# A change to a kernel

A Trainium2 kernel in raw Bass. Each change is traced through the code before it is run; then its result is given, and at the end why.

## The inputs

From the reference program:

~~~python
kernel_name = 'mk_decoder_postln_d1_seqx_r4_2f5ab5'
~~~

The reference program's inputs, by name, type and shape:

~~~text
x: float32 [8, 256, 256]
ctx_1024: float32 [8, 256, 256]
L0_attn_Wq: float32 [256, 256]
L0_attn_Wk: float32 [256, 256]
L0_attn_Wv: float32 [256, 256]
L0_attn_Wf: float32 [256, 256]
L0_attn_g_norm_w: float32 [64]
L0_attn_Wo: float32 [256, 256]
L0_xattn_W_Q: float32 [16, 256, 16]
L0_xattn_W_K: float32 [16, 256, 16]
L0_xattn_W_V: float32 [16, 256, 16]
L0_xattn_g_w: float32 [256, 256]
L0_xattn_g_b: float32 [256]
L0_xattn_out_w: float32 [256, 256]
L0_xattn_out_b: float32 [256]
L0_ffn_w1: float32 [256, 1024]
L0_ffn_b1: float32 [1024]
L0_ffn_w2: float32 [1024, 256]
L0_ffn_b2: float32 [256]
~~~

## The kernel

This version passes the check below. Parts that the changes do not touch are left out, as marked.

~~~python
import numpy as np
import concourse.bass as bass
from concourse import mybir
from concourse.alu_op_type import AluOpType as ALU
F32 = mybir.dt.float32
ACT = mybir.ActivationFunctionType
AX = mybir.AxisListType
B, T, D = 8, 256, 256
P = 128
NC = T // P
KK = D // P
HA, MA = 4, 64
HB, EB = 16, 16
F = 1024
NF = F // P
TT = 512
# ... lines 17 to 19 left out
PACK = T * KK
def decoder_kernel(nc, x_tok, x_feat, c_feat, wq, wk, wv, wf, gcol, wo, rq, rk, rv, gw, gb, ow, ob,
                   w1, b1, w2, b2, ident, mask, decay_w, rope, parity, state_mask, out):
    def sb(name, shape):
        return nc.alloc_sbuf_tensor(name, shape, F32)
    def sem(name):
        return nc.alloc_semaphore(name)
    def halves(ap):
        return ap.rearrange("p (c d) -> p c d", c=NC)
    W2 = sb("W2", [P, NF, D])
    Wq, Wk, Wv, Wf = (W2[:, 2 * n:2 * n + 2, :] for n in range(4))
    Wo, Gcol = sb("Wo", [P, KK, D]), sb("Gcol", [P, 1])
    RQ, RK, RV, GW, OW = (sb(n, [P, KK, D]) for n in ("RQ", "RK", "RV", "GW", "OW"))
    GB, OB, B2 = sb("GB", [P, D]), sb("OB", [P, D]), sb("B2", [P, D])
    B1 = sb("B1", [P, NF])
    Ident = sb("Ident", [P, P])
    Mask = sb("Mask", [P, 2, P])
    DecayW = sb("DecayW", [P, 3, P])
    Rope = sb("Rope", [P, 4, NC, D])
    Parity = sb("Parity", [P, 2])
    StateMask = sb("StateMask", [P, KK, P])
# ... lines 41 to 50 stand in the diff
    Sm = sb("Sm", [P, 3, PACK])
    lg, pe_x, paT = sb("lg", [P, PACK]), sb("pe_x", [P, PACK]), sb("paT", [P, KK, NC, P])
    pa = pe_x
    mx, Zs, ms, zz, rn = (sb(n, [P, NC * HA]) for n in ("mx", "Zs", "ms", "zz", "rn"))
    PT = Sm
# ... lines 56 to 58 left out
    xres, yA, x1 = sb("xres", [P, NC, D]), sb("yA", [P, NC, D]), sb("x1", [P, NC, D])
    bnA, mvA, rsA = sb("bnA", [P, NC, 6]), sb("mvA", [P, NC, 2]), sb("rsA", [P, NC])
    cT = sb("cT", [P, KK, T])
    x1b, x1T = sb("x1b", [P, NC, D]), sb("x1T", [P, KK, NC, P])
    qc, qs, kc, ks = (sb(n, [P, PACK]) for n in ("qc", "qs", "kc", "ks"))
    qx, kx, vb = qc, kc, sb("vb", [P, D])
    Vp = sb("Vp", [P, NC * KK, HB // KK * (P + EB)])
    gz, gt = sb("gz", [P, PACK]), sb("gt", [P, PACK])
# ... lines 67 to 71 left out
    NR = 8
    RS = 3
    Sb = sb("Sb", [P, RS, PACK])
    rsq = gz
    rvar, rr = sb("rvar", [P, NC * HB]), sb("rr", [P, NC * HB])
    rnm, rgT = ks, qs.ap().rearrange("p (g c t) -> p g c t", g=KK, c=NC)
# ... lines 78 to 99 stand in the diff
    s_kbTp, s_kbT = sem("kbT_psum"), sem("kbT")
    s_Lp, s_lg, s_mx, s_lc, s_pe = sem("L_psum"), sem("logits"), sem("logit_max"), sem("logits_shifted"), sem("p_exp")
    s_Z, s_zz, s_pa, s_paTp, s_paT = sem("p_sum"), sem("p_sum_sq"), sem("p_decayed"), sem("paT_psum"), sem("paT")
    s_PTp, s_PT, s_Hvp, s_Hv = sem("PT_psum"), sem("PT_masked"), sem("Hv_psum"), sem("Hv")
    s_Op, s_osq, s_ms, s_rn0, s_rn, s_on = sem("O_psum"), sem("O_sq"), sem("O_ms"), sem("rn_var"), sem("rn"), sem("O_normed")
    s_onTp, s_onT, s_Yp, s_yA = sem("onT_psum"), sem("onT"), sem("Y_psum"), sem("yA")
    s_bnA, s_mvA, s_rsA, s_x1 = sem("bnA"), sem("mvA"), sem("rsA"), sem("x1")
    s_va, s_zz2 = sem("varA_eps"), sem("Z2_eps")
    s_x1b, s_x1Tp, s_x1T = sem("x1_plus_bias"), sem("x1T_psum"), sem("x1T")
    s_bqp, s_bkp, s_bvp, s_bgp = sem("bq_psum"), sem("bk_psum"), sem("bv_psum"), sem("bg_psum")
    s_qcs, s_kcs, s_qx, s_kx, s_vb = sem("q_rope_parts"), sem("k_rope_parts"), sem("q_roped"), sem("k_roped"), sem("bv")
    s_gz, s_gt, s_gate = sem("gate_z"), sem("gate_tanh"), sem("gate")
    s_qxTp, s_kxTp, s_qxT, s_qxP, s_kxT = sem("qxT_psum"), sem("kxT_psum"), sem("qxT"), sem("qxP"), sem("kxT")
    s_Stp, s_St = sem("state_psum"), sem("state")
    s_Sbp, s_Sb, s_ret = sem("ret_scores_psum"), sem("ret_scores"), sem("ret_group_summed")
    s_rsq, s_rvar, s_rr0, s_rr, s_rnm, s_rg = sem("ret_sq"), sem("ret_var"), sem("ret_var_eps"), sem("ret_rstd"), sem("ret_normed"), sem("ret_gated")
    s_rgTp, s_rgT, s_Y2p, s_yB = sem("rgT_psum"), sem("rgT"), sem("Y2_psum"), sem("yB")
    s_bnB, s_mvB, s_rsB, s_x2, s_x2k = sem("bnB"), sem("mvB"), sem("rsB"), sem("x2"), sem("x2_kept")
    s_vb2 = sem("varB_eps")
    s_x2Tp, s_x2T = sem("x2T_psum"), sem("x2T_kept")
    s_hp, s_h, s_hused = sem("h_psum"), sem("h_gelu"), sem("h_used")
    s_x2b, s_yFp, s_yF = sem("x2_plus_b2"), sem("yF_psum"), sem("yF")
    s_bnF, s_mvF, s_rsF, s_xo = sem("bnF"), sem("mvF"), sem("rsF"), sem("xo")
    s_vf = sem("varF_eps")
    def heads(ap, h):
        return ap.rearrange("p (g e) -> p g e", g=NC * h)
    def per_head(stat, h, e):
        return stat.unsqueeze(2).to_broadcast([P, NC * h, e])
    def after(eng, semaphore, count):
        if not isinstance(count, int) or count > 0:
            eng.wait_ge(semaphore, count)
    def quarters(ap, n):
        return ap.rearrange("p (h t) -> p h t", h=n)
    mask_two = Mask.ap().rearrange("p a t -> p (a t)").unsqueeze(1).to_broadcast([P, 2, 2 * P])
    causal_two = Mask[:, 0, :].unsqueeze(1).to_broadcast([P, 2, P])
    causal_four = Mask[:, 0, :].unsqueeze(1).to_broadcast([P, 4, P])
    def wide(b, c, hh):
        o = c * D + hh * MA
        return bank[b][:, o:o + P]
# ... lines 139 to 144 left out
    def swapped(ap):
        return ap.rearrange("p (n two) -> p n two", two=2)[:, :, ::-1]
    block = nc.Block()
# ... lines 148 to 216 stand in the diff
                mm(bank[0][:, 0:D], DecayW[:, 0, :], f_all[:, i, 0:D], start=True, stop=True)
                mm(bank[0][:, D:2 * D], DecayW[:, 0, :], f_all[:, i, D:2 * D], start=True, stop=True).then_inc(s_Ep, 1)
# ... lines 219 to 226 stand in the diff
                    for hh in range(2):
                        r = slice(64 * hh, 64 * hh + 64)
                        last = mm(bank[2 + hh][:, g * T:(g + 1) * T], kTs[r, g * T:g * T + P], qTs[r, g * T:(g + 1) * T],
                                  start=True, stop=True)
                last.then_inc(s_Sp, 1)
                pe.wait_ge(s_ek, i + 1)
                pe.wait_ge(s_ex01, i + 1)
                for g in range(KK):
                    for hh in range(2):
                        r = slice(64 * hh, 64 * hh + 64)
                        last = mm(bank[hh][:, g * P:(g + 1) * P], kTs[r, g * T + P:(g + 1) * T],
# ... lines 238 to 250 left out
            def a_logits(i):
                pe.wait_ge(s_kb, i + 1)
                pe.wait_ge(s_kb01, i + 1)
                for g in range(KK):
                    for hh in range(2):
                        m, m1 = slice(g * P, (g + 1) * P), slice(D + g * P, D + (g + 1) * P)
                        mm(wide(2 + g, 0, hh), Sm[:, hh, g * T:g * T + P], kb[:, m], start=True, stop=True, skip_group_check=True)
                        mm(wide(2 + g, 1, hh), Sm[:, hh, g * T + P:(g + 1) * T], kb01[:, m], start=True, stop=False, skip_group_check=True)
                        last = mm(wide(2 + g, 1, hh), Sm[:, 2, (2 * hh + g) * P:(2 * hh + g + 1) * P], kb[:, m1],
                                  start=False, stop=True, skip_group_check=True)
                last.then_inc(s_Lp, 1)
            def a_paT(i):
                transposes(bank[1], pa, s_pa, i + 1, s_paTp, chunk_major=False)
            def a_weights(i):
                pe.wait_ge(s_kbT, i + 1)
                pe.wait_ge(s_paT, i + 1)
                for g in range(KK):
                    for c in range(NC):
                        for hh in range(2):
                            r, o = slice(64 * hh, 64 * hh + 64), (2 * g + c) * P
                            last = mm(bank[2 + hh][:, o:o + P], kbT[r, g, c, :], paT[r, g, c, :], start=True, stop=True)
# ... lines 272 to 279 stand in the diff
                pe.wait_ge(s_PT, 2 * i + 2)
                pe.wait_ge(s_Hv, i + 1)
# ... lines 282 to 289 stand in the diff
            def project(dst, srcT, w, done):
                for c in range(NC):
                    for kk in range(KK):
                        last = mm(dst[:, c * D:(c + 1) * D], srcT[:, kk, c * P:(c + 1) * P] if len(srcT.shape) == 3
                                  else srcT[:, kk, c, :], w[:, kk, :], start=kk == 0, stop=kk == KK - 1)
                last.then_inc(done, 1)
            def a_onT(i):
                transposes(bank[2], on, s_on, 2 * i + 2, s_onTp, chunk_major=False)
            def a_project(i):
                pe.wait_ge(s_onT, i + 1)
# ... lines 300 to 308 stand in the diff
                project(bank[5], x1T, RQ, s_bqp)
                pe.wait_ge(s_kcs, i + 1)
                project(bank[6], x1T, GW, s_bgp)
            def b_v(i):
                after(pe, s_rnm, i)
                project(bank[7], cT, RV, s_bvp)
            def b_ropedT(i):
                pe.wait_ge(s_gz, i + 1)
                transposes(bank[6], kx, s_kx, i + 1, s_kxTp)
                transposes(bank[5], qx, s_qx, i + 1, s_qxTp)
            def b_state(i):
                pe.wait_ge(s_vb, i + 1)
                for g in range(KK):
                    last = mm(bank[7][:, g * P:(g + 1) * P], kx[:, g * P:(g + 1) * P], vb[:, g * P:(g + 1) * P],
                              start=True, stop=True)
                last.then_inc(s_Stp, 1)
            def b_scores(i, n):
                c, j = n // 4, n % 4
                r = slice(32 * j, 32 * j + 32)
                if n == 0:
                    pe.wait_ge(s_kxT, i + 1)
                    pe.wait_ge(s_qxP, i + 1)
                    after(pe, s_x2T, i)
                if n >= RS:
                    pe.wait_ge(s_Sb, NR * i + n - RS + 1)
                for g in range(KK):
                    last = mm(bank[4 + n % RS][:, g * T:(g + 1) * T], kxT[r, g, c, :], qxP[r, g, c, :, :], start=True, stop=True)
                last.then_inc(s_Sbp, 1)
            def b_sum(i, n):
                c, j = n // 4, n % 4
                pe.wait_ge(s_Sb, NR * i + n + 1)
                if n == 0:
                    pe.wait_ge(s_St, i + 1)
                    for g in range(KK):
                        mm(bank[7][:, D + g * P:D + (g + 1) * P], qxT[:, g, :], St[:, g, :], start=g == 0, stop=False,
                           skip_group_check=True)
                for g in range(KK):
                    for par in range(2):
                        h = 2 * j + par
                        last = mm(bank[7][:, c * D + g * P:c * D + (g + 1) * P],
                                  Sb[:, n % RS, (2 * g + par) * P:(2 * g + par + 1) * P],
# ... lines 350 to 363 stand in the diff
                if c is not None:
                    b_rgT(c)
                if b is not None:
# ... lines 367 to 371 left out
                    a_kbT(a)
                if b is not None:
                    b_qg(b)
# ... lines 375 to 431 stand in the diff
                        last = mm(bank[f % 4][:, rr2 * T:(rr2 + 1) * T], W1[:, kk, f * P:(f + 1) * P],
                                  x2T_all[:, 2 * n + rr2, kk * T:(kk + 1) * T], start=kk == 0 and rr2 == 0, stop=kk == KK - 1,
                                  skip_group_check=True)
                last.then_inc(s_hp, 1)
            def ffn_down(n, f):
                pe.wait_ge(s_h, NF * n + f + 1)
                if f == 0:
                    after(pe, s_yF, 4 * n)
                for t in range(4):
                    last = mm(bank[4 + t // 2][:, (t % 2) * D:(t % 2 + 1) * D], hT[:, f, t * P:(t + 1) * P], W2[:, f, :],
# ... lines 442 to 445 left out
            def ffn(n):
                for f in range(3):
                    ffn_up(n, f)
                for f in range(NF):
                    if f + 3 < NF:
                        if f + 3 >= 4:
                            pe.wait_ge(s_h, NF * n + f)
# ... lines 453 to 455 left out
            with pe.Fori(1, NT) as n:
                ffn(n)
# ... lines 458 to 480 stand in the diff
                evacuate0(j, 0)
                evacuate0(j, 1)
# ... lines 483 to 494 stand in the diff
                activation(ex[:], f_all[:, i, :], ACT.Exp, scale=0.125).then_inc(s_ex, 1)
                act.wait_ge(s_Ep, i + 1)
                after(act, s_pa, i)
                activation(eq.ap().rearrange("p (g c x) -> p c g x", g=KK, c=NC),
                           bank[0].ap().rearrange("p (c g x) -> p c g x", g=KK, c=NC), ACT.Exp).then_inc(s_eq, 1)
                activation(ek[:], bank[0][:], ACT.Exp, scale=-1.0).then_inc(s_ek, 1)
# ... lines 501 to 506 left out
            def a_exp(i):
                act.wait_ge(s_lc, i + 1)
                after(act, s_onTp, i)
                activation(pe_x[:], lg[:], ACT.Exp, scale=1.0 / 32.0).then_inc(s_pe, 1)
            def a_state(i):
                act.wait_ge(s_Hvp, i + 1)
                after(act, s_Op, i)
                for hh in range(2):
                    r = slice(64 * hh, 64 * hh + 64)
                    last = activation(Hv[r, :].rearrange("p (g m) -> p g m", g=KK)[:, :, 64 * hh:64 * hh + 64],
                                      bank[0][r, 0:D].rearrange("p (g m) -> p g m", g=KK)[:, :, 64 * hh:64 * hh + 64], ACT.Copy)
                last.then_inc(s_Hv, 1)
# ... lines 519 to 526 left out
            def a_onT(i):
                act.wait_ge(s_onTp, i + 1)
                after(act, s_Yp, i)
                activation(onT.ap().rearrange("p g c t -> p (g c t)"), bank[2][:], ACT.Copy).then_inc(s_onT, 1)
# ... lines 531 to 544 left out
            def b_kxT(i):
                act.wait_ge(s_kxTp, i + 1)
                activation(kxT.ap().rearrange("p g c t -> p (g c t)"), bank[6][:], ACT.Copy).then_inc(s_kxT, 1)
            def b_qxT(i):
                act.wait_ge(s_qxTp, i + 1)
                qp = bank[5].ap().rearrange("p (g c t) -> p (g c) t", g=KK, c=NC)
                for par in range(2):
                    activation(qxP[:, :, :, par, :].rearrange("p g c t -> p (g c) t"), qp, ACT.Copy,
                               scale=Parity[:, par:par + 1])
                activation(qxT[:], bank[5].ap().rearrange("p (g c t) -> p g c t", g=KK, c=NC)[:, :, 1, :],
                           ACT.Copy).then_inc(s_qxP, 1)
            def b_square(i):
                act.wait_ge(s_ret, NR * (i + 1))
                act.wait_ge(s_gate, i + 1)
                activation(rsq[:], bank[7][:], ACT.Square).then_inc(s_rsq, 1)
            def b_rgT(i):
                act.wait_ge(s_rgTp, i + 1)
                act.wait_ge(s_qx, i + 1)
                activation(qs[:], bank[4][:], ACT.Copy).then_inc(s_rgT, 1)
# ... lines 564 to 570 stand in the diff
                    b_rgT(c)
                if b is not None:
                    b_x1T(b)
                if a is not None:
# ... lines 575 to 605 stand in the diff
                    act.wait_ge(s_hp, NF * n + f + 1)
                    after(act, s_hused, NF * n)
                    activation(hT[:, f, :], bank[f % 4][:], ACT.Gelu, bias=B1[:, f:f + 1]).then_inc(s_h, 1)
            ffn(0)
            with act.Fori(1, NT) as n:
                ffn(n)
        @block.vector
        def _(dve):
            v = nc.vector
            def evacuate0(j, r):
# ... lines 616 to 625 stand in the diff
            evacuate0(0, 1)
# ... lines 627 to 632 stand in the diff
                dve.wait_ge(s_y, counts * (i + 1))
                for c in range(tiles):
# ... lines 635 to 639 left out
            def layer_norm_apply(i, y, mv, rs, s_rs, tiles, dst, s_dst):
# ... lines 641 to 668 left out
            def a_sum(i):
                dve.wait_ge(s_pe, i + 1)
                after(dve, s_zz, i)
                v.tensor_reduce(Zs[:], heads(pe_x[:], HA), AX.X, ALU.add).then_inc(s_Z, 1)
                dve.wait_ge(s_Z, i + 1)
                v.scalar_tensor_tensor(pa[:], eq[:], BIG, pe_x[:], ALU.min, ALU.mult).then_inc(s_pa, 1)
            def a_weights(i):
                for hh in range(2):
                    dve.wait_ge(s_PTp, i + 1)
                    v.tensor_tensor(quarters(PT[:, hh, :], 4), quarters(bank[2 + hh][:], 4), causal_four, ALU.mult).then_inc(s_PT, 1)
            def a_norm(i):
# ... lines 680 to 685 stand in the diff
                    v.tensor_tensor(packed(on[:, g * D:(g + 1) * D]), used(g),
                                    rn[:, 4 * g:4 * g + 4].unsqueeze(2).to_broadcast([P, 4, MA]), ALU.mult).then_inc(s_on, 1)
            def a_residual(i):
                dve.wait_ge(s_Yp, i + 1)
                dve.wait_ge(s_xres, 16 * (i + 1))
                v.tensor_tensor(yA.ap().rearrange("p c d -> p (c d)"), xres.ap().rearrange("p c d -> p (c d)"), bank[3][:],
                                ALU.add).then_inc(s_yA, 1)
                layer_norm_stats(i, yA, bnA, mvA, s_yA, s_bnA, s_mvA, NC)
            def a_x1(i):
                after(dve, s_x1b, i)
                layer_norm_apply(i, yA, mvA, rsA, s_rsA, NC, x1, s_x1)
# ... lines 697 to 714 left out
            def b_mask(i, n):
                dve.wait_ge(s_Sbp, NR * i + n + 1)
                if n >= RS:
                    dve.wait_ge(s_ret, NR * i + n - RS + 1)
                v.tensor_tensor(quarters(Sb[:, n % RS, :], 4), quarters(bank[4 + n % RS][:], 4), causal_four, ALU.mult).then_inc(s_Sb, 1)
# ... lines 720 to 723 left out
            def b_gated(i):
                dve.wait_ge(s_rr, i + 1)
                dve.wait_ge(s_kx, i + 1)
                v.tensor_tensor(heads(rnm[:], HB), heads(bank[7][:], HB), per_head(rr[:], HB, EB), ALU.mult).then_inc(s_rnm, 1)
                dve.wait_ge(s_rnm, i + 1)
                v.tensor_tensor(rg[:], rnm[:], gate[:], ALU.mult).then_inc(s_rg, 1)
            def b_residual(i):
                dve.wait_ge(s_Y2p, i + 1)
                dve.wait_ge(s_x1b, i + 1)
                v.tensor_tensor(yB.ap().rearrange("p c d -> p (c d)"), x1b.ap().rearrange("p c d -> p (c d)"), bank[4][:],
                                ALU.add).then_inc(s_yB, 1)
                layer_norm_stats(i, yB, bnB, mvB, s_yB, s_bnB, s_mvB, NC)
            def b_x2(i):
# ... lines 737 to 743 stand in the diff
                if b is not None:
                    b_rope(b, 6, s_bkp, kc, ks, 1, s_kcs, s_kxTp, s_Stp, s_rgTp)
                if c is not None:
                    b_residual(c)
                if b is not None:
                    b_rope(b, 5, s_bqp, qc, qs, 0, s_qcs, s_qxTp, s_Y2p)
                    b_gate(b)
                if c is not None:
                    b_x2(c)
                if b is not None:
                    b_gate2(b)
                if a is not None:
                    a_softmax(a)
# ... lines 757 to 780 stand in the diff
            v.tensor_reduce(RVmean[:], rv_heads, AX.X, ALU.add).then_inc(s_rvm, 1)
            dve.wait_ge(s_rvm, 1)
            v.tensor_scalar(RVmean[:], RVmean[:], 1.0 / EB, None, ALU.mult).then_inc(s_rvm, 1)
# ... lines 784 to 795 stand in the diff
                dve.wait_ge(s_hused, NF * (n + 1))
                for t in range(4):
                    v.tensor_tensor(yF[:, t, :], x2b[:, t, :], bank[4 + t // 2][:, (t % 2) * D:(t % 2 + 1) * D], ALU.add)\
                        .then_inc(s_yF, 1)
                after(dve, s_out, 16 * n)
                layer_norm_stats(n, yF, bnF, mvF, s_yF, s_bnF, s_mvF, 4, counts=4)
                layer_norm_apply(n, yF, mvF, rsF, s_rsF, 4, xo, s_xo)
            ffn(0)
            with dve.Fori(1, NT) as n:
                ffn(n)
        @block.gpsimd
        def _(pool):
            g = nc.gpsimd
            def rstd(dst, var, eps, n, s_mid, s_done, i):
# ... lines 810 to 819 stand in the diff
                pool.wait_ge(s_ex01, i + 1)
                pool.wait_ge(s_sg, i + 1)
                after(pool, s_Hvp, i)
                g.tensor_tensor(kb01[:], ex01[:], ex[:, 0:D], ALU.mult).then_inc(s_kb01, 1)
            def a_decayed(i):
                pool.wait_ge(s_Z, i + 1)
                g.tensor_tensor(zz[:], Zs[:], Zs[:], ALU.mult).then_inc(s_zz, 1)
            def a_norm(i):
                pool.wait_ge(s_zz, i + 1)
                g.tensor_tensor(zz[:], zz[:], EpsA[:].to_broadcast([P, NC * HA]), ALU.mult).then_inc(s_zz2, 1)
# ... lines 830 to 835 left out
            def a_rstd(i):
                pool.wait_ge(s_mvA, NC * (i + 1))
                after(pool, s_x1, NC * i)
                rstd(rsA[:], mvA[:, :, 1], Eps, NC, s_va, s_rsA, i)
# ... lines 840 to 843 left out
            def b_rope_k(i):
                pool.wait_ge(s_kcs, i + 1)
                g.tensor_tensor(kx[:], kc[:], ks[:], ALU.add).then_inc(s_kx, 1)
            def b_rope_q(i):
                pool.wait_ge(s_qcs, i + 1)
                g.tensor_tensor(qx[:], qc[:], qs[:], ALU.add).then_inc(s_qx, 1)
            def b_norm(i):
                pool.wait_ge(s_rvar, i + 1)
                after(pool, s_rnm, i)
                rstd(rr[:], rvar[:], EpsB, NC * HB, s_rr0, s_rr, i)
            def b_rstd(i):
                pool.wait_ge(s_mvB, NC * (i + 1))
                after(pool, s_x2, NC * i)
# ... lines 857 to 863 stand in the diff
                    b_rope_k(b)
                if c is not None:
                    b_rstd(c)
                if b is not None:
                    b_rope_q(b)
                    b_bias(b)
# ... lines 870 to 889 stand in the diff
                after(pool, s_yF, 4 * n)
                for r in range(2):
                    last = g.tensor_tensor(x2b[:, 2 * r:2 * r + 2, :], halves(x2_all[:, 2 * n + r, :]), both_chunks(B2[:]), ALU.add)
                last.then_inc(s_x2b, 1)
                pool.wait_ge(s_mvF, 4 * (n + 1))
                after(pool, s_xo, 4 * n)
                rstd(rsF[:], mvF[:, :, 1], Eps, 4, s_vf, s_rsF, n)
            ffn(0)
            with pool.Fori(1, NT) as n:
                ffn(n)
def shape_constants():
    s = np.arange(P)
    causal = (s[:, None] <= s[None, :]).astype(np.float32)
    mask = np.stack([causal, np.ones((P, P), np.float32)], axis=1)
    mid = P // 2 - 1
    src, tok = s[:, None], s[None, :]
# ... lines 906 to 908 left out
    decay_w = np.stack([own, later, nxt], axis=1) / np.float32(8.0)
# ... lines 910 to 912 left out
    scale = np.power(base[None, :], power, dtype=f32)
# ... lines 914 to 925 left out
    rope = np.stack(tables, axis=1).astype(f32)
    parity = np.stack([(s // EB) % 2 == 0, (s // EB) % 2 == 1], axis=1).astype(f32)
    head = s // EB
    state_mask = np.zeros((P, KK, P), f32)
    for g in range(KK):
        state_mask[:, g, :] = (head[:, None] == head[None, :]) * (gam.astype(np.float64)[g * 8 + head] ** P)[:, None]
    return dict(ident=np.eye(P, dtype=f32), mask=mask, decay_w=decay_w.astype(f32), rope=rope,
                parity=parity, state_mask=state_mask)
# ... lines 934 to 949 left out
        x_tok=tokens(x), x_feat=features(x), c_feat=features(ctx_1024),
        wq=weight(L0_attn_Wq), wk=weight(L0_attn_Wk), wv=weight(L0_attn_Wv), wf=weight(L0_attn_Wf),
        gcol=np.concatenate([L0_attn_g_norm_w] * 2)[:, None], wo=weight(L0_attn_Wo),
        rq=head_weight(L0_xattn_W_Q), rk=head_weight(L0_xattn_W_K), rv=head_weight(L0_xattn_W_V),
        gw=weight(L0_xattn_g_w.transpose(1, 0)), gb=row(L0_xattn_g_b),
        ow=weight(L0_xattn_out_w.transpose(1, 0)), ob=row(L0_xattn_out_b),
        w1=weight(L0_ffn_w1), b1=L0_ffn_b1.reshape(NF, P).transpose(1, 0), w2=weight(L0_ffn_w2), b2=row(L0_ffn_b2),
# ... lines 957 to 968 left out
~~~

## The check

Each version is built for the chip and then run in the instruction-level simulator with its race detector on. The run must end, and the outputs must be finite and agree with the reference within bounds. A version can fail by a data race, a semaphore race, a deadlock, NaN or inf, wrong values, a read of memory that it has not written, or a refusal by the build. The simulator fills memory that was never written with NaN and refuses most reads of bytes that still belong to an earlier tile. The race detector takes semaphore waits and drains, with what follows from them, as order. Queue order serves between TensorE's matmuls and transposes, except in the row-tile case below; on another engine it does not order a compute instruction's write after an earlier compute instruction's read, whatever the distance. It also counts as data races, when nothing orders them, two engines on one PSUM bank and 32-partition quadrant, reads included; two matmuls from different row tiles of one tiling mode into one bank and quadrant; and two Pool instructions in which different Q7 cores both read or both write the same 16 partitions, the cores being counted from each operand's start partition. A wait on an engine's compute instruction covers its earlier compute instructions. Most reads of SBUF or PSUM bytes last written under another tensor's name are refused, padding included.

## Change 1, to the kernel above

~~~diff
--- before.py
+++ after.py
@@ -41,10 +41,10 @@
     Half = sb("Half", [P, NC * HB])
     One, Eps, EpsA, EpsB = (sb(n, [P, 1]) for n in ("One", "Eps", "EpsA", "EpsB"))
     RVmean = sb("RVmean", [P, KK * HB])
-    qT_all, kT_all = sb("qT_all", [P, B, PACK]), sb("kT_all", [P, B, PACK])
-    v_all, e_all, f_all = sb("v_all", [P, B, PACK]), sb("e_all", [P, B, PACK]), sb("f_all", [P, B, PACK])
+    e_all, f_all = sb("e_all", [P, B, PACK]), sb("f_all", [P, B, PACK])
     x2_all, x2T_all = e_all, f_all
-    kTs, qTs = sb("kTs", [P, PACK]), sb("qTs", [P, PACK])
+    xTp, thq, thk = sb("xTp", [P, KK, T]), sb("thq", [P, PACK]), sb("thk", [P, PACK])
+    kTs, qTs, vs = sb("kTs", [P, PACK]), sb("qTs", [P, PACK]), sb("vs", [P, PACK])
     eq, ek, ex = sb("eq", [P, PACK]), sb("ek", [P, PACK]), sb("ex", [P, PACK])
     ex01, kb01 = sb("ex01", [P, D]), sb("kb01", [P, D])
     kb, kbT = sb("kb", [P, PACK]), sb("kbT", [P, KK, NC, P])
@@ -78,22 +78,22 @@
     rg = rnm
     yB, x2 = x1b, sb("x2", [P, NC, D])
     xT = [halves(qc[:]), halves(qs[:])]
-    thq, thk, az = (Sb[:, 0, :], Sb[:, 1, :]), (Sb[:, 2, :], gz[:]), (kc[:], ks[:])
+    az = kc[:], ks[:]
     bnB, mvB, rsB = sb("bnB", [P, NC, 6]), sb("mvB", [P, NC, 2]), sb("rsB", [P, NC])
-    W1 = v_all[:, 0:4, :].rearrange("p (k a) b -> p k (a b)", k=KK)
-    hT = qT_all
-    x2b, yF, xo = (kT_all[:, 2 * n:2 * n + 2, :].rearrange("p a (b d) -> p (a b) d", d=D) for n in range(3))
+    W1, hT = sb("W1", [P, KK, F]), sb("hT", [P, NF, TT])
+    x2b, yF, xo = (sb(n, [P, 4, D]) for n in ("x2b", "yF", "xo"))
     bnF, mvF, rsF = sb("bnF", [P, 4, 6]), sb("mvF", [P, 4, 2]), sb("rsF", [P, 4])
     bank = [nc.alloc_psum_tensor(f"bank{n}", [P, 512], F32) for n in range(8)]
-    s_w_loop0, s_w_a, s_w_b, s_w_f = sem("w_loop0"), sem("w_a"), sem("w_b"), sem("w_f")
+    s_w_loop0, s_w_qkv, s_w_a, s_w_b, s_w_f = sem("w_loop0"), sem("w_qkv"), sem("w_a"), sem("w_b"), sem("w_f")
     s_xT = [sem("xT_even"), sem("xT_odd")]
+    s_xTp = sem("xTp_in")
     s_xres, s_cT, s_out = sem("xres_in"), sem("cT_in"), sem("out_stored")
     s_half, s_wo, s_ow, s_rvm, s_rv = sem("half"), sem("wo_scaled"), sem("ow_halved"), sem("rv_mean"), sem("rv_centred")
     s_Vp0 = sem("value_windows_cleared")
     s_qp, s_kp, s_vp, s_zp = sem("q_psum"), sem("k_psum"), sem("v_psum"), sem("z_psum")
     s_thq, s_thk, s_v, s_az, s_e = sem("q_tanh"), sem("k_tanh"), sem("v_kept"), sem("z_abs"), sem("z_exp")
     s_q, s_k, s_mz, s_ln, s_f = sem("q_kept"), sem("k_kept"), sem("z_min"), sem("z_ln"), sem("f_kept")
-    s_kTs, s_qTs, s_ex, s_sg = sem("kT_copied"), sem("qT_copied"), sem("gate_exp"), sem("slot_gain")
+    s_ex, s_sg = sem("gate_exp"), sem("slot_gain")
     s_Ep, s_E01p, s_eq, s_ek, s_ex01 = sem("E_psum"), sem("E01_psum"), sem("e_query"), sem("e_key"), sem("e_next")
     s_kb, s_kb01 = sem("key_gain"), sem("key_gain_next")
     s_Sp, s_Sm = sem("S_psum"), sem("S_masked")
@@ -148,69 +148,73 @@
     with block:
         @block.sync
         def _(sp):
-            for w, src in ((Wf, wf), (Wv, wv), (Wq, wq), (Wk, wk)):
-                sp.dma_start(w, src).then_inc(s_w_loop0, 16)
+            sp.dma_start(Wf, wf).then_inc(s_w_loop0, 16)
             def load_xT(j, r):
                 if not isinstance(j, int):
-                    sp.wait_ge(s_kp, 2 * j + r - 1)
-                sp.dma_start(xT[r], x_feat[2 * j + r]).then_inc(s_xT[r], 16)
+                    sp.wait_ge(s_zp, 2 * j + r - 1)
+                sp.dma_start(xT[r][:], x_feat[2 * j + r]).then_inc(s_xT[r], 16)
             load_xT(0, 0)
             load_xT(0, 1)
-            for w, src in ((DecayW, decay_w), (Ident, ident), (Mask, mask), (Wo, wo), (Gcol, gcol)):
-                sp.dma_start(w[:], src).then_inc(s_w_a, 16)
+            sp.dma_start(xTp[:], x_feat[0]).then_inc(s_xTp, 16)
+            for w, src in ((Wv, wv), (Wq, wq), (Wk, wk)):
+                sp.dma_start(w, src).then_inc(s_w_qkv, 16)
             with sp.Fori(1, B // 2) as j:
                 load_xT(j, 0)
                 load_xT(j, 1)
-            for w, src in ((RQ, rq), (RK, rk), (RV, rv), (GW, gw), (OW, ow), (GB, gb), (OB, ob),
-                           (Rope, rope), (Parity, parity), (StateMask, state_mask)):
-                sp.dma_start(w[:], src).then_inc(s_w_b, 16)
             sp.dma_start(xres[:], x_tok[0]).then_inc(s_xres, 16)
             sp.dma_start(cT[:], c_feat[0]).then_inc(s_cT, 16)
+            sp.wait_ge(s_kp, 1)
+            sp.dma_start(xTp[:], x_feat[1]).then_inc(s_xTp, 16)
+            def load_rows(i):
+                sp.wait_ge(s_kp, i)
+                sp.dma_start(xTp[:], x_feat[i]).then_inc(s_xTp, 16)
+                sp.wait_ge(s_yA, i - 1)
+                sp.dma_start(xres[:], x_tok[i - 1]).then_inc(s_xres, 16)
+                sp.wait_ge(s_bvp, i - 1)
+                sp.dma_start(cT[:], c_feat[i - 1]).then_inc(s_cT, 16)
+            with sp.Fori(2, B) as i:
+                load_rows(i)
+            sp.wait_ge(s_yA, B - 1)
+            sp.dma_start(xres[:], x_tok[B - 1]).then_inc(s_xres, 16)
+            sp.wait_ge(s_bvp, B - 1)
+            sp.dma_start(cT[:], c_feat[B - 1]).then_inc(s_cT, 16)
             sp.wait_ge(s_kp, B)
-            for w, src in ((B1, b1), (W2, w2), (B2, b2)):
-                sp.dma_start(w[:], src).then_inc(s_w_f, 16)
-            with sp.Fori(1, B) as i:
-                sp.wait_ge(s_yA, i)
-                sp.dma_start(xres[:], x_tok[i]).then_inc(s_xres, 16)
-                sp.wait_ge(s_bvp, i)
-                sp.dma_start(cT[:], c_feat[i]).then_inc(s_cT, 16)
-            sp.wait_ge(s_Op, 4)
-            sp.dma_start(W1, w1).then_inc(s_w_f, 16)
+            sp.dma_start(W2[:], w2).then_inc(s_w_f, 16)
             with sp.Fori(0, NT) as n:
                 sp.wait_ge(s_xo, 4 * n + 4)
-                sp.dma_start(out[n], xo).then_inc(s_out, 16)
+                sp.dma_start(out[n], xo[:]).then_inc(s_out, 16)
             sp.wait_ge(s_out, 16 * NT)
         @block.tensor
         def _(pe):
             mm, tr = nc.tensor.matmul, nc.tensor.transpose
-            def project0(j, r):
+            def forget0(j, r):
                 n = 2 * j + r
                 pe.wait_ge(s_xT[r], 16 * (j + 1))
                 if not isinstance(j, int):
                     pe.wait_ge(s_mz, n - 1)
-                    pe.wait_ge(s_e, n - 1)
-                for w, o, consumer, s in ((Wf, 3, None, s_zp), (Wv, 2, s_v, s_vp)):
-                    if consumer is not None and not isinstance(j, int):
-                        pe.wait_ge(consumer, n - 1)
-                    for c in range(NC):
-                        for kk in range(KK):
-                            last = mm(bank[4 * r + o][:, c * D:(c + 1) * D], xT[r][:, kk, c * P:(c + 1) * P], w[:, kk, :],
-                                      start=kk == 0, stop=kk == KK - 1)
-                    last.then_inc(s, 1)
-                for w, o, consumer, s in ((Wq, 0, s_q, s_qp), (Wk, 1, s_k, s_kp)):
-                    if not isinstance(j, int):
-                        pe.wait_ge(consumer, n - 1)
-                    for g in range(KK):
-                        for kk in range(KK):
-                            last = mm(bank[4 * r + o][:, g * T:(g + 1) * T], w[:, kk, g * P:(g + 1) * P], xT[r][:, kk, :],
-                                      start=kk == 0, stop=kk == KK - 1)
-                    last.then_inc(s, 1)
-            pe.wait_ge(s_w_loop0, 64)
-            project0(0, 0)
-            project0(0, 1)
+                    pe.wait_ge(s_az, n - 1)
+                for c in range(NC):
+                    for kk in range(KK):
+                        last = mm(bank[4 * r + 3][:, c * D:(c + 1) * D], xT[r][:, kk, c * P:(c + 1) * P], Wf[:, kk, :],
+                                  start=kk == 0, stop=kk == KK - 1)
+                last.then_inc(s_zp, 1)
+            pe.wait_ge(s_w_loop0, 16)
+            forget0(0, 0)
+            forget0(0, 1)
             with pe.Fori(1, B // 2) as j:
-                project0(j, 0)
-                project0(j, 1)
+                forget0(j, 0)
+                forget0(j, 1)
+            def p_v(i):
+                pe.wait_ge(s_xTp, 16 * (i + 1))
+                after(pe, s_Sb, NR * (i - 2) + 6)
+                project(bank[6], xTp, Wv, s_vp)
+            def p_qk(i, b, w, done, n):
+                after(pe, s_Sb, NR * (i - 2) + n)
+                for g in range(KK):
+                    for kk in range(KK):
+                        last = mm(bank[b][:, g * T:(g + 1) * T], w[:, kk, g * P:(g + 1) * P], xTp[:, kk, :],
+                                  start=kk == 0, stop=kk == KK - 1)
+                last.then_inc(done, 1)
             def a_decay(i):
                 pe.wait_ge(s_f, i + 1)
                 after(pe, s_on, 2 * i)
@@ -219,8 +223,8 @@
                 mm(bank[1][:, 0:D], DecayW[:, 1, :], f_all[:, i, 0:D], start=True, stop=False)
                 mm(bank[1][:, 0:D], DecayW[:, 2, :], f_all[:, i, D:2 * D], start=False, stop=True).then_inc(s_E01p, 1)
             def a_scores(i):
-                pe.wait_ge(s_kTs, i + 1)
-                pe.wait_ge(s_qTs, i + 1)
+                pe.wait_ge(s_k, i + 1)
+                pe.wait_ge(s_q, i + 1)
                 after(pe, s_onT, i)
                 after(pe, s_yA, i)
                 for g in range(KK):
@@ -272,8 +276,9 @@
                 last.then_inc(s_PTp, 1)
             def a_state(i):
                 pe.wait_ge(s_kbT, i + 1)
-                for g in range(KK):
-                    last = mm(bank[0][:, g * P:(g + 1) * P], kb01[:, g * P:(g + 1) * P], v_all[:, i, g * P:(g + 1) * P],
+                pe.wait_ge(s_v, i + 1)
+                for g in range(KK):
+                    last = mm(bank[0][:, g * P:(g + 1) * P], kb01[:, g * P:(g + 1) * P], vs[:, g * P:(g + 1) * P],
                               start=True, stop=True)
                 last.then_inc(s_Hvp, 1)
             def a_out(i):
@@ -282,8 +287,8 @@
                 for g in range(KK):
                     for hh in range(2):
                         m, m1 = slice(g * P, (g + 1) * P), slice(D + g * P, D + (g + 1) * P)
-                        mm(wide(g, 0, hh), PT[:, hh, 2 * g * P:(2 * g + 1) * P], v_all[:, i, m], start=True, stop=True, skip_group_check=True)
-                        mm(wide(g, 1, hh), PT[:, hh, (2 * g + 1) * P:(2 * g + 2) * P], v_all[:, i, m1],
+                        mm(wide(g, 0, hh), PT[:, hh, 2 * g * P:(2 * g + 1) * P], vs[:, m], start=True, stop=True, skip_group_check=True)
+                        mm(wide(g, 1, hh), PT[:, hh, (2 * g + 1) * P:(2 * g + 2) * P], vs[:, m1],
                            start=True, stop=False, skip_group_check=True)
                         last = mm(wide(g, 1, hh), paT[:, g, 1, :], Hv[:, m], start=False, stop=True, skip_group_check=True)
                 last.then_inc(s_Op, 1)
@@ -300,9 +305,10 @@
                 project(bank[3], onT, Wo, s_Yp)
             def b_k(i):
                 pe.wait_ge(s_cT, 16 * (i + 1))
-                after(pe, s_Sb, NR * i)
+                after(pe, s_v, i + 2)
                 project(bank[6], cT, RK, s_bkp)
             def b_x1T(i):
+                after(pe, s_k, i + 2)
                 transposes(bank[5], x1.ap().rearrange("p c d -> p (c d)"), s_x1, NC * (i + 1), s_x1Tp)
             def b_qg(i):
                 pe.wait_ge(s_x1T, i + 1)
@@ -350,14 +356,14 @@
                                   Vp[:, c * KK + g, h * P:(h + 1) * P], start=False, stop=True, skip_group_check=True)
                 last.then_inc(s_ret, 1)
             def b_rgT(i):
-                pe.wait_ge(s_Sb, NR * (i + 1))
+                after(pe, s_q, i + 3)
                 transposes(bank[4], rg, s_rg, i + 1, s_rgTp)
             def b_project(i):
                 pe.wait_ge(s_rgT, i + 1)
                 project(bank[4], rgT, OW, s_Y2p)
             def b_x2T(i):
                 transposes(bank[4], x2.ap().rearrange("p c d -> p (c d)"), s_x2, NC * (i + 1), s_x2Tp)
-            def step(a, b, c):
+            def step(p, a, b, c):
                 if a is not None:
                     a_decay(a)
                     a_scores(a)
@@ -375,57 +381,66 @@
                 if a is not None:
                     a_logits(a)
                 if b is not None:
+                    b_ropedT(b)
                     b_v(b)
                 if c is not None:
                     b_x2T(c)
-                if b is not None:
-                    b_ropedT(b)
+                if a is not None:
+                    a_state(a)
+                if b is not None:
                     b_state(b)
                     for n in range(RS):
                         b_scores(b, n)
                 if a is not None:
                     a_paT(a)
-                    a_state(a)
-                if b is not None:
-                    for n in range(2):
-                        b_sum(b, n)
-                        b_scores(b, n + RS)
+                if b is not None:
+                    b_sum(b, 0)
+                    b_scores(b, 3)
                 if a is not None:
                     a_weights(a)
                 if b is not None:
-                    for n in range(2, 4):
-                        b_sum(b, n)
-                        b_scores(b, n + RS)
+                    b_sum(b, 1)
+                    b_scores(b, 4)
+                    b_sum(b, 2)
                 if a is not None:
                     a_out(a)
                 if b is not None:
+                    b_scores(b, 5)
+                    b_sum(b, 3)
+                    b_scores(b, 6)
                     b_sum(b, 4)
                     b_scores(b, 7)
                     b_sum(b, 5)
+                if p is not None:
+                    p_v(p)
+                if a is not None:
+                    a_onT(a)
+                if b is not None:
                     b_sum(b, 6)
-                if a is not None:
-                    a_onT(a)
+                if p is not None:
+                    p_qk(p, 4, Wq, s_qp, 7)
+                if a is not None:
+                    a_project(a)
                 if b is not None:
                     b_sum(b, 7)
-                if a is not None:
-                    a_project(a)
+                if p is not None:
+                    p_qk(p, 5, Wk, s_kp, 8)
             pe.wait_ge(s_w_a, 5 * 16)
-            pe.wait_ge(s_v, B)
+            pe.wait_ge(s_az, B)
             pe.wait_ge(s_mz, B)
-            pe.wait_ge(s_e, B)
-            pe.wait_ge(s_q, B)
-            pe.wait_ge(s_k, B)
+            pe.wait_ge(s_w_qkv, 3 * 16)
+            step(0, None, None, None)
             pe.wait_ge(s_wo, 1)
-            step(0, None, None)
+            step(1, 0, None, None)
             pe.wait_ge(s_w_b, 10 * 16)
             pe.wait_ge(s_rv, 1)
             pe.wait_ge(s_ow, 1)
-            step(1, 0, None)
-            step(2, 1, 0)
+            step(2, 1, 0, None)
             with pe.Fori(3, B) as i:
-                step(i, i - 1, i - 2)
-            step(None, B - 1, B - 2)
-            step(None, None, B - 1)
+                step(i, i - 1, i - 2, i - 3)
+            step(None, B - 1, B - 2, B - 3)
+            step(None, None, B - 1, B - 2)
+            step(None, None, None, B - 1)
             def ffn_up(n, f):
                 for kk in range(KK):
                     for rr2 in range(2):
@@ -458,23 +473,22 @@
         @block.scalar
         def _(act):
             activation = nc.scalar.activation
+            act.wait_ge(s_w_loop0, 16)
+            for w, src in ((DecayW, decay_w), (Ident, ident), (Mask, mask), (Wo, wo), (Gcol, gcol)):
+                act.dma_start(w[:], src).then_inc(s_w_a, 16)
+            for w, src in ((RQ, rq), (RK, rk), (RV, rv), (GW, gw), (OW, ow), (GB, gb), (OB, ob),
+                           (Rope, rope), (Parity, parity), (StateMask, state_mask)):
+                act.dma_start(w[:], src).then_inc(s_w_b, 16)
+            for w, src in ((W1, w1), (B1, b1), (B2, b2)):
+                act.dma_start(w[:], src).then_inc(s_w_f, 16)
             def evacuate0(j, r):
                 n = 2 * j + r
                 act.wait_ge(s_zp, n + 1)
                 if not isinstance(j, int):
                     act.wait_ge(s_e, n - 1)
                 activation(az[r], bank[4 * r + 3][:], ACT.Abs).then_inc(s_az, 1)
-                act.wait_ge(s_vp, n + 1)
-                activation(v_all[:, n, :], bank[4 * r + 2][:], ACT.Copy).then_inc(s_v, 1)
                 act.wait_ge(s_az, n + 1)
                 activation(e_all[:, n, :], az[r], ACT.Exp, scale=-1.0).then_inc(s_e, 1)
-                if not isinstance(j, int):
-                    act.wait_ge(s_q, n - 1)
-                    act.wait_ge(s_k, n - 1)
-                act.wait_ge(s_qp, n + 1)
-                activation(thq[r], bank[4 * r + 0][:], ACT.Tanh, scale=0.5).then_inc(s_thq, 1)
-                act.wait_ge(s_kp, n + 1)
-                activation(thk[r], bank[4 * r + 1][:], ACT.Tanh, scale=0.5).then_inc(s_thk, 1)
             evacuate0(0, 0)
             evacuate0(0, 1)
             with act.Fori(1, B // 2) as j:
@@ -483,12 +497,15 @@
             act.wait_ge(s_e, B)
             with act.Fori(0, B) as i:
                 activation(e_all[:, i, :], e_all[:, i, :], ACT.Ln, bias=1.0).then_inc(s_ln, 1)
+            def p_v(i):
+                act.wait_ge(s_vp, i + 1)
+                after(act, s_Op, i)
+                activation(vs[:], bank[6][:], ACT.Copy).then_inc(s_v, 1)
+            def p_tanh(i, b, ready, th, done, used_by):
+                act.wait_ge(ready, i + 1)
+                after(act, used_by, i)
+                activation(th[:], bank[b][:], ACT.Tanh, scale=0.5).then_inc(done, 1)
             def a_gains(i):
-                act.wait_ge(s_k, i + 1)
-                act.wait_ge(s_q, i + 1)
-                after(act, s_Sp, 2 * i)
-                activation(kTs[:], kT_all[:, i, :], ACT.Copy).then_inc(s_kTs, 1)
-                activation(qTs[:], qT_all[:, i, :], ACT.Copy).then_inc(s_qTs, 1)
                 act.wait_ge(s_f, i + 1)
                 after(act, s_kb, i)
                 after(act, s_kb01, i)
@@ -564,7 +581,7 @@
             def b_x2T(i):
                 act.wait_ge(s_x2Tp, i + 1)
                 activation(x2T_all[:, i, :], bank[4][:], ACT.Copy).then_inc(s_x2T, 1)
-            def step(a, b, c):
+            def step(p, a, b, c):
                 if a is not None:
                     a_gains(a)
                 if c is not None:
@@ -575,31 +592,38 @@
                     a_kbT(a)
                 if b is not None:
                     b_gate(b)
+                    b_kxT(b)
+                    b_qxT(b)
                     b_v(b)
+                if a is not None:
+                    a_exp(a)
                 if c is not None:
                     b_x2T(c)
                 if a is not None:
-                    a_exp(a)
-                if b is not None:
-                    b_kxT(b)
-                    b_qxT(b)
-                if a is not None:
+                    a_state(a)
                     a_paT(a)
-                    a_state(a)
                     a_square(a)
+                if p is not None:
+                    p_v(p)
+                if a is not None:
                     a_onT(a)
+                if p is not None:
+                    p_tanh(p, 4, s_qp, thq, s_thq, s_q)
                 if b is not None:
                     b_square(b)
+                if p is not None:
+                    p_tanh(p, 5, s_kp, thk, s_thk, s_k)
             act.wait_ge(s_half, 1)
             act.wait_ge(s_Vp0, 1)
-            step(0, None, None)
+            step(0, None, None, None)
+            step(1, 0, None, None)
             act.wait_ge(s_w_b, 10 * 16)
-            step(1, 0, None)
-            step(2, 1, 0)
+            step(2, 1, 0, None)
             with act.Fori(3, B) as i:
-                step(i, i - 1, i - 2)
-            step(None, B - 1, B - 2)
-            step(None, None, B - 1)
+                step(i, i - 1, i - 2, i - 3)
+            step(None, B - 1, B - 2, B - 3)
+            step(None, None, B - 1, B - 2)
+            step(None, None, None, B - 1)
             act.wait_ge(s_w_f, 4 * 16)
             def ffn(n):
                 for f in range(NF):
@@ -616,10 +640,10 @@
                 n = 2 * j + r
                 dve.wait_ge(s_az, n + 1)
                 v.tensor_scalar(f_all[:, n, :], bank[4 * r + 3][:], 0.0, None, ALU.min).then_inc(s_mz, 1)
-                dve.wait_ge(s_thq, n + 1)
-                v.scalar_tensor_tensor(qT_all[:, n, :], thq[r], 1.0, bank[4 * r][:], ALU.add, ALU.mult).then_inc(s_q, 1)
-                dve.wait_ge(s_thk, n + 1)
-                v.scalar_tensor_tensor(kT_all[:, n, :], thk[r], 1.0, bank[4 * r + 1][:], ALU.add, ALU.mult).then_inc(s_k, 1)
+            def p_swish(i, b, th, ready, dst, done):
+                dve.wait_ge(ready, i + 1)
+                after(dve, s_Sp, 2 * i)
+                v.scalar_tensor_tensor(dst[:], th[:], 1.0, bank[b][:], ALU.add, ALU.mult).then_inc(done, 1)
             for tile, value in ((Hv, 0.0), (Half, -0.5), (One, 1.0), (Eps, EPS), (EpsA, MA * EPS), (EpsB, EB * EPS)):
                 dve.memset(tile[:], value).then_inc(s_half, 1)
             evacuate0(0, 0)
@@ -627,6 +651,9 @@
             with dve.Fori(1, B // 2) as j:
                 evacuate0(j, 0)
                 evacuate0(j, 1)
+            with dve.Fori(0, B) as i:
+                dve.wait_ge(s_ln, i + 1)
+                v.tensor_tensor(f_all[:, i, :], f_all[:, i, :], e_all[:, i, :], ALU.subtract).then_inc(s_f, 1)
             dve.wait_ge(s_w_a, 5 * 16)
             v.tensor_scalar(Wo[:], Wo[:], Gcol[:, 0:1], MA ** 0.5, ALU.mult, ALU.mult).then_inc(s_wo, 1)
             def layer_norm_stats(i, y, bn, mv, s_y, s_bn, s_mv, tiles, counts=1):
@@ -680,6 +707,7 @@
                 dve.wait_ge(s_osq, 2 * i + 2)
                 after(dve, s_rn0, i)
                 v.tensor_reduce(ms[:], heads(osq[:], HA), AX.X, ALU.add).then_inc(s_ms, 1)
+            def a_normed(i):
                 dve.wait_ge(s_rn, i + 1)
                 dve.wait_ge(s_paTp, i + 1)
                 for g in range(KK):
@@ -737,7 +765,7 @@
                 after(dve, s_x2k, i)
                 after(dve, s_x2Tp, i)
                 layer_norm_apply(i, yB, mvB, rsB, s_rsB, NC, x2, s_x2)
-            def step(a, b, c):
+            def step(p, a, b, c):
                 if a is not None:
                     a_keys(a)
                     a_mask(a)
@@ -757,24 +785,35 @@
                     a_sum(a)
                 if b is not None:
                     b_state(b)
-                    for n in range(5):
+                    for n in range(4):
                         b_mask(b, n)
                 if a is not None:
                     a_weights(a)
                 if b is not None:
-                    for n in range(5, 8):
-                        b_mask(b, n)
+                    b_mask(b, 4)
+                    b_mask(b, 5)
                 if a is not None:
                     a_norm(a)
                 if b is not None:
+                    b_mask(b, 6)
+                if a is not None:
+                    a_normed(a)
+                if b is not None:
+                    b_mask(b, 7)
+                if p is not None:
+                    p_swish(p, 4, thq, s_thq, qTs, s_q)
+                if a is not None:
+                    a_residual(a)
+                if b is not None:
                     b_norm(b)
                 if a is not None:
-                    a_residual(a)
+                    a_x1(a)
                 if b is not None:
                     b_gated(b)
-                if a is not None:
-                    a_x1(a)
-            step(0, None, None)
+                if p is not None:
+                    p_swish(p, 5, thk, s_thk, kTs, s_k)
+            step(0, None, None, None)
+            step(1, 0, None, None)
             dve.wait_ge(s_w_b, 10 * 16)
             v.tensor_scalar(OW[:], OW[:], 0.5 * EB ** 0.5, None, ALU.mult).then_inc(s_ow, 1)
             rv_heads = RV.ap().rearrange("p k (h e) -> p (k h) e", e=EB)
@@ -784,12 +823,12 @@
             dve.wait_ge(s_rvm, 2)
             v.tensor_tensor(rv_heads, rv_heads, RVmean.ap().unsqueeze(2).to_broadcast([P, KK * HB, EB]), ALU.subtract)\
                 .then_inc(s_rv, 1)
-            step(1, 0, None)
-            step(2, 1, 0)
+            step(2, 1, 0, None)
             with dve.Fori(3, B) as i:
-                step(i, i - 1, i - 2)
-            step(None, B - 1, B - 2)
-            step(None, None, B - 1)
+                step(i, i - 1, i - 2, i - 3)
+            step(None, B - 1, B - 2, B - 3)
+            step(None, None, B - 1, B - 2)
+            step(None, None, None, B - 1)
             def ffn(n):
                 dve.wait_ge(s_x2b, n + 1)
                 after(dve, s_xo, 4 * n)
@@ -810,10 +849,6 @@
                 g.tensor_tensor(dst, var, eps[:].to_broadcast([P, n]), ALU.add).then_inc(s_mid, 1)
                 pool.wait_ge(s_mid, i + 1)
                 g.tensor_tensor(dst, dst, Half[:, 0:n], ALU.pow).then_inc(s_done, 1)
-            with pool.Fori(0, B) as i:
-                pool.wait_ge(s_ln, i + 1)
-                pool.wait_ge(s_mz, i + 1)
-                g.tensor_tensor(f_all[:, i, :], f_all[:, i, :], e_all[:, i, :], ALU.subtract).then_inc(s_f, 1)
             def a_inputs(i):
                 pool.wait_ge(s_ex, i + 1)
                 g.tensor_tensor(ex[:], One[:].to_broadcast([P, PACK]), ex[:], ALU.subtract).then_inc(s_sg, 1)
@@ -857,7 +892,7 @@
                 rstd(rsB[:], mvB[:, :, 1], Eps, NC, s_vb2, s_rsB, i)
                 pool.wait_ge(s_x2, NC * (i + 1))
                 g.tensor_copy(x2_all[:, i, :], x2.ap().rearrange("p c d -> p (c d)")).then_inc(s_x2k, 1)
-            def step(a, b, c):
+            def step(p, a, b, c):
                 if a is not None:
                     a_inputs(a)
                 if b is not None:
@@ -870,20 +905,20 @@
                 if a is not None:
                     a_decayed(a)
                     a_norm(a)
+                    a_rstd(a)
                 if b is not None:
                     b_norm(b)
-                if a is not None:
-                    a_rstd(a)
             g.memset(Vp[:], 0.0).then_inc(s_Vp0, 1)
             pool.wait_ge(s_half, 6)
-            step(0, None, None)
+            step(0, None, None, None)
+            step(1, 0, None, None)
             pool.wait_ge(s_w_b, 10 * 16)
-            step(1, 0, None)
-            step(2, 1, 0)
+            step(2, 1, 0, None)
             with pool.Fori(3, B) as i:
-                step(i, i - 1, i - 2)
-            step(None, B - 1, B - 2)
-            step(None, None, B - 1)
+                step(i, i - 1, i - 2, i - 3)
+            step(None, B - 1, B - 2, B - 3)
+            step(None, None, B - 1, B - 2)
+            step(None, None, None, B - 1)
             pool.wait_ge(s_w_f, 4 * 16)
             pool.wait_ge(s_x2k, B)
             def ffn(n):
~~~

### Trace

**1. Hunks in order.**
- Buffers: the per-batch q, k and v stores go. xTp, thq, thk and vs come, W1, hT, x2b, yF and xo get their own tensors, and az is kc and ks.
- Semaphores: s_w_qkv and s_xTp are new; s_kTs and s_qTs go.
- SP: x_feat is loaded again through xTp, and rows are reloaded in `load_rows`.
- PE: `forget0` on banks 3 and 7; `p_v` on bank 6; `p_qk` on banks 4 and 5; new waits in `b_k`, `b_x1T` and `b_rgT`; steps take p, a, b, c.
- ACT: weight DMAs, `p_v`, `p_tanh`, reordered step.
- DVE: `p_swish`, the s_f loop moved here from Pool, split `a_norm`.
- Pool: s_f loop removed, reordered step.

**2. Weight counts.** s_w_loop0 gets one DMA, 16, and is waited at 16. s_w_qkv gets three, 48, waited at `3 * 16`. s_w_a gets five, s_w_b ten. s_w_f gets W1, B1, B2 from ACT and W2 from SP, 64 in all, waited at `4 * 16`. All agree. W2 overlays Wq, Wk, Wv and Wf; `sp.wait_ge(s_kp, B)` follows the last PE read of those.

**3. Gate phase.** `forget0` for n = 2 writes bank 3 after s_mz >= 1 and s_az >= 1, which closes both readers of n = 0. The refill of xT[0] at j = 1 waits s_zp >= 1, the end of its only reader. az[0] is rewritten after s_e >= 1. The step phase begins on PE with s_az and s_mz at 8. Later writes to kc and ks on DVE follow its s_ln wait, and Ln follows `act.wait_ge(s_e, B)`.

**4. The moved subtraction.** Pool waited on both s_ln and s_mz. DVE now waits only `dve.wait_ge(s_ln, i + 1)` and reads f_all[:, i, :], which DVE itself wrote under s_mz. Is that write complete? For i up to 5, the chain Abs(7), s_zp = 8, PE's wait s_mz >= 6 covers it. For i = 6 and 7 no semaphore covers it; only queue order remains. min(6) stands eight DVE instructions ahead of subtract(6), and min(7) eight ahead of subtract(7). The Trainium skill's Vector page measures stale same-engine reads for consecutive operations and reports that one intervening operation removes them, so real stale data is unlikely. The stated check denies queue order to a write after an earlier read and is less explicit on this direction. This stays open as a possible race.

**5. xTp and vs.** xTp(1) is loaded after s_kp >= 1, xTp(2) after s_kp >= 2; `p_v(i)` waits 16(i + 1). Only one load is in flight at a time. vs(i) is written after s_v's producer waits s_Op >= i, and both vs readers, `a_state` and `a_out`, stand before that increment on PE. `a_state` waits s_v >= i + 1, and `a_out` follows it.

**6. thq, thk, qTs, kTs.** `p_tanh` waits on s_q or s_k >= i before it overwrites the input of the previous swish. `p_swish` waits s_Sp >= 2i, so both score groups of the previous a are done. `a_scores` waits s_k and s_q >= i + 1. These close.

**7. Banks 4 to 6, p after b.** In step p = 3, b is 1. `p_v(3)` waits s_Sb >= 8 + 6 = 14, the mask n = 5, which is bank 4 + 5 % 3 = 6 and its last use. `p_qk(3, 4)` waits 15, mask n = 6, bank 4. `p_qk(3, 5)` waits 16, mask n = 7, bank 5. For p = 1 the earlier readers are covered by `a_state(0)` with s_v >= 1 and `a_scores(0)` with s_q, s_k >= 1.

**8. Banks 4 to 6, b and c after p, in the middle.** In step(3, 2, 1, 0), `b_k(1)` waits s_v >= 3, and p = 0, 1, 2 have given 3. `b_x1T(1)` waits s_k >= 3, also reached. `b_rgT(0)` waits s_q >= 3, reached. In the loop's last trip, i = 7: b = 5 needs 7 and c = 4 needs 7; p = 0 to 6 give 7.

**9. The same waits in the tail.** B = 8. s_v is incremented once per p in ACT's `p_v`, s_q and s_k once per p in `p_swish`. The trips with p are step(0), step(1), step(2) and the loop 3 to 7: eight in all. The old increments in `evacuate0` are removed. So each of the three ends at 8.
- step(None, 7, 6, 5): `b_k(6)` needs s_v >= 8, `b_x1T(6)` s_k >= 8, `b_rgT(5)` s_q >= 8. All are met.
- step(None, None, 7, 6): `after(pe, s_q, i + 3)` with i = 6 asks s_q >= 9. `after(pe, s_v, i + 2)` with i = 7 asks s_v >= 9. `after(pe, s_k, i + 2)` with i = 7 asks s_k >= 9.
- step(None, None, None, 7): `b_rgT(7)` asks s_q >= 10.

Does `after` cap the count? It reads `if not isinstance(count, int) or count > 0: eng.wait_ge(semaphore, count)`; 9 is passed through. The call of `b_k` lies in unprinted lines, but `b_rgT(c)` under `if c is not None` is printed in PE's step, so a wait for 9 is issued regardless. PE stops there for ever. `b_rgT(6)` never runs, s_rgTp never rises, ACT's `b_rgT` stands, and no ffn output appears.

**10. Could something stop sooner?** SP: `load_rows(2)` waits s_kp 2, s_yA 1, s_bvp 1. The last comes from b = 0 in step 2, which does not need anything SP loads later. `load_rows(3)` waits s_kp 3, met at the end of step 2. The trailing s_yA >= 7 and s_bvp >= 7 come from a = 6 and b = 6. PE's reordered step sets `a_state` on bank 0 after kbT, and ACT's `a_state` now precedes its `a_paT`, with PE's `a_state` likewise ahead of `a_paT`. `b_ropedT` needs s_gz, which DVE's `b_gate` raises. DVE masks 0 to 3, weights, 4, 5 match PE's sums; mask 6 needs score 6, issued after `b_sum(3)`, and `a_normed` then frees `a_onT`. No cycle shows.

**11. Weighing.** The certain fault is the tail wait for 9 on counters that end at 8, present on every schedule. Ahead of it in time stands the uncertain self-ordered read of f_all for batches 6 and 7, which the detector may report. The forecast is a hang in step(None, None, B - 1, B - 2), with the race as the lesser possibility.

Verdict before the run: it deadlocks (chance of passing: 2 in 100).

### Result

The version failed with a data race.

~~~text
RaceCondition: Single-core race (core 0)
READ(f_all) without proper synchronization with prior op WRITE(f_all) which is DVE instruction #13, but this READ is only synchronized with DVE instructions through #12.
Prior Instruction I-1776 : DVE TensorScalarPtr out=[dt.float32@f_all_set:R[DVE_tmp_1774][[4096, 128], [1, 512]]] in=[dt.float32@bank3_set:[[512, 128], [1, 512]], 0] op0=AluOpType.min reverse0=False op1=AluOpType.bypass reverse1=False apply_transpose=False is_tensor_scalar_addr=False is_scalar_tensor_tensor=False is_tensor_tensor_scan=False negate_second_output=False  update:S[z_min]++1
Current Instruction I-1797 : DVE TensorTensor out=[dt.float32@f_all_set:R[DVE_tmp_1802][[4096, 128], [1, 512]]] in=[dt.float32@f_all_set:R[DVE_tmp_1802][[4096, 128], [1, 512]], dt.float32@e_all_set:R[DVE_tmp_1804][[4096, 128], [1, 512]]] op=AluOpType.subtract  update:S[f_kept]++1
~~~

## Trying a fix

Step 4 found this: after six memsets, DVE #13 is min(6), and s_mz >= 6 reaches the subtraction only through #12. DVE needs s_mz at B before its s_f loop. Step 9's tail waits for 9 and 10 on s_v, s_k and s_q need a cap at B.

~~~diff
--- before.py
+++ after.py
@@ -306,8 +306,8 @@
             def b_k(i):
                 pe.wait_ge(s_cT, 16 * (i + 1))
-                after(pe, s_v, i + 2)
+                after(pe, s_v, min(i + 2, B) if isinstance(i, int) else i + 2)
                 project(bank[6], cT, RK, s_bkp)
             def b_x1T(i):
-                after(pe, s_k, i + 2)
+                after(pe, s_k, min(i + 2, B) if isinstance(i, int) else i + 2)
                 transposes(bank[5], x1.ap().rearrange("p c d -> p (c d)"), s_x1, NC * (i + 1), s_x1Tp)
             def b_qg(i):
@@ -357,5 +357,5 @@
                 last.then_inc(s_ret, 1)
             def b_rgT(i):
-                after(pe, s_q, i + 3)
+                after(pe, s_q, min(i + 3, B) if isinstance(i, int) else i + 3)
                 transposes(bank[4], rg, s_rg, i + 1, s_rgTp)
             def b_project(i):
@@ -652,4 +652,5 @@
                 evacuate0(j, 0)
                 evacuate0(j, 1)
+            dve.wait_ge(s_mz, B)
             with dve.Fori(0, B) as i:
                 dve.wait_ge(s_ln, i + 1)
~~~

All eight minima complete before any subtraction, including batches 6 and 7. In the tail the three counters end at 8, so capped waits are reachable; loop waits reach at most 7. Bank reuse without a new p stays covered, because PE's last `b_sum` of the earlier step waited for every mask. The remaining risk is a race in reordered code with left-out lines, hidden so far by the early stop. Chance of passing: 82 in 100.

The patched version passed the check.

The run confirms that both mends together pass the check; it was not run on a chip. The patch cures the fault: `dve.wait_ge(s_mz, B)` puts all eight minima before the subtractions. It also orders subtract(0) to subtract(5) after the last two minima, which a semaphore wait for `i + 1` in the loop would not ask. The capped tail waits were not tested alone, so the predicted hang stands on the count.

## Why change 1 failed

The rule comes from the check: on DVE only semaphore waits, drains and what follows from them are order. Before the change, Pool's `pool.wait_ge(s_mz, i + 1)` protected the read. In the tail, a wait for more than a counter's total number of increments never returns; before the change, `b_k` and `b_rgT` waited on s_Sb counts that the masks reach, and `b_x1T` had no such bank wait of its own.

On a chip, other DVE operations stand between each minimum and its subtraction. The Vector engine page of the Trainium skill reports that one intervening DVE operation removes the measured stale read, so likely only the checker objects to the read; the page also says that AWS's compiler treats such a read as needing a semaphore. The tail hang would be real on a chip too.

The trace in hindsight. Step 4 held the cause with the right numbers, but left it open, calling the check "less explicit on this direction". The check lists what counts as order, and DVE queue order is not in it, so for batches 6 and 7 the race was certain. Step 11 then called it "uncertain" and ranked the tail wait above it, although the gate phase runs long before the tail. The distance argument from the skill page bears on the chip, not on the detector.

Step 9's arithmetic holds. No run showed that hang, since the race came first, and the patched version caps those counts at B, where the eight increments suffice.

To carry over. When an elementwise loop moves onto the engine that wrote its input, recount which of those writes the remaining waits cover, since the wait dropped as redundant may have been the only order for the last trips. Rank such a gap by the checker's rule, and judge the chip separately.
